# Loading the first-layer expert bias into four partitions and spreading it over all 128 with Vector-engine shuffles

A Trainium2 kernel in raw Bass for eight cores, reviewed for correctness before it was run.

## The reference

~~~python
import numpy as np
import jax
import jax.numpy as jnp
def _softmax(x, axis=-1):
    return jax.nn.softmax(x, axis=axis)
def _gelu(x):
    return jax.nn.gelu(x, approximate=True)
def _silu(x):
    return jax.nn.silu(x)
def _sigmoid(x):
    return jax.nn.sigmoid(x)
def _layernorm(x, axis=-1, eps=1e-5):
    m = jnp.mean(x, axis=axis, keepdims=True)
    v = jnp.var(x, axis=axis, keepdims=True)
    return (x - m) / jnp.sqrt(v + eps)
def _scatter_add(tgt, idx, src, axis=0):
    return tgt.at[idx].add(src)
def _segment_sum(src, seg, n):
    return jax.ops.segment_sum(src, seg, n)
kernel_name = 'mk_prb_d1_jaxref_1024_58c630'
def setup_inputs(seed: int = 0):
    np.random.seed(seed)
    _w = jnp.asarray
    def _L0_attn_setup():
        import math
        import jax, jax.numpy as jnp
        import numpy as np
        N_HEADS = 16
        D_EMBED = 1024
        key = jax.random.key(seed)
        ks = jax.random.split(key, 5)
        b, l, d = (2, 2048, D_EMBED)
        return {'x': jax.random.normal(ks[0], (b, l, d), dtype=jnp.float32), 'w_in': jax.random.normal(ks[1], (3 * d, d), dtype=jnp.float32) * 0.02, 'b_in': jax.random.normal(ks[2], (3 * d,), dtype=jnp.float32) * 0.02, 'w_out': jax.random.normal(ks[3], (d, d), dtype=jnp.float32) * 0.02, 'b_out': jax.random.normal(ks[4], (d,), dtype=jnp.float32) * 0.02}
    _L0_attn_in = _L0_attn_setup()
    def _L0_ffn_setup():
        import jax, jax.numpy as jnp
        import numpy as np
        TOP_K = 2
        key = jax.random.key(seed)
        ks = jax.random.split(key, 6)
        B, T, H, E, F = (2, 2048, 1024, 8, 4096)
        s = 0.02
        return {'hidden_states': jax.random.normal(ks[0], (B, T, H), dtype=jnp.float32), 'router_w': jax.random.normal(ks[1], (E, H), dtype=jnp.float32) * s, 'w1': jax.random.normal(ks[2], (E, F, H), dtype=jnp.float32) * s, 'b1': jax.random.normal(ks[3], (E, F), dtype=jnp.float32) * s, 'w2': jax.random.normal(ks[4], (E, H, F), dtype=jnp.float32) * s, 'b2': jax.random.normal(ks[5], (E, H), dtype=jnp.float32) * s}
    _L0_ffn_in = _L0_ffn_setup()
    _d = {
        "L0_attn_x": _L0_attn_in["x"],
        "L0_attn_w_in": _L0_attn_in["w_in"],
        "L0_attn_b_in": _L0_attn_in["b_in"],
        "L0_attn_w_out": _L0_attn_in["w_out"],
        "L0_attn_b_out": _L0_attn_in["b_out"],
        "L0_ffn_router_w": _L0_ffn_in["router_w"],
        "L0_ffn_w1": _L0_ffn_in["w1"],
        "L0_ffn_b1": _L0_ffn_in["b1"],
        "L0_ffn_w2": _L0_ffn_in["w2"],
        "L0_ffn_b2": _L0_ffn_in["b2"],
    }
    _x0 = _d["L0_attn_x"]
    _d["L0_attn_x"] = jax.random.normal(jax.random.fold_in(jax.random.key(seed), 1), (8, 2048, 1024), dtype=_x0.dtype)
    del _x0
    return _d
def reference(L0_attn_x, L0_attn_w_in, L0_attn_b_in, L0_attn_w_out, L0_attn_b_out, L0_ffn_router_w, L0_ffn_w1, L0_ffn_b1, L0_ffn_w2, L0_ffn_b2):
    def _L0_attn_ref(x, w_in, b_in, w_out, b_out):
        import math
        import jax, jax.numpy as jnp
        import numpy as np
        N_HEADS = 16
        D_EMBED = 1024
        b, l, d = x.shape
        h = N_HEADS
        scale = 1.0 / math.sqrt(d // h)
        x_proj = (x @ w_in.T + b_in).reshape(b, l, h, -1)
        q, k, v = jnp.split(x_proj, 3, axis=-1)
        att = jnp.einsum('blhd,bmhd->blmh', q, k) * scale
        att = jax.nn.softmax(att, axis=2)
        opt = jnp.einsum('blmh,blhd->blhd', att, v).reshape(b, l, d)
        return opt @ w_out.T + b_out
    def _L0_ffn_ref(hidden_states, router_w, w1, b1, w2, b2):
        import jax, jax.numpy as jnp
        import numpy as np
        TOP_K = 2
        x = hidden_states
        router_logits = jnp.einsum('bth,eh->bte', x, router_w)
        topk_values, topk_indices = jax.lax.top_k(router_logits, TOP_K)
        topk_weights = jax.nn.softmax(topk_values.astype(jnp.float32), axis=-1).astype(x.dtype)
        h1 = jnp.einsum('bth,efh->btef', x, w1) + b1
        h1 = jax.nn.gelu(h1, approximate=False)
        expert_outputs = jnp.einsum('btef,ehf->bteh', h1, w2) + b2
        gather_idx = topk_indices[..., None]
        topk_expert_outputs = jnp.take_along_axis(expert_outputs, gather_idx, axis=2)
        mixed_output = jnp.sum(topk_expert_outputs * topk_weights[..., None], axis=2)
        return mixed_output
    x = L0_attn_x
    xn = _layernorm(x, axis=-1)
    x = x + _L0_attn_ref(xn, L0_attn_w_in, L0_attn_b_in, L0_attn_w_out, L0_attn_b_out) + _L0_ffn_ref(xn, L0_ffn_router_w, L0_ffn_w1, L0_ffn_b1, L0_ffn_w2, L0_ffn_b2)
    return x
~~~

## The kernel before

This version passed the check below.

Parts that the change does not touch are left out, as marked.

~~~python
import numpy as np
import concourse.bass as bass
import concourse.mybir as mybir
from concourse.bass_utils import run_bass_kernel_spmd
F32 = mybir.dt.float32
BF16 = mybir.dt.bfloat16
I32 = mybir.dt.int32
U32 = mybir.dt.uint32
AF = mybir.ActivationFunctionType
ALU = mybir.AluOpType
AX = mybir.AxisListType.X
T = 2048
D = 1024
NH = 16
E = 8
F = 4096
NTT = 16
NR = 32
NT = 39
NP = 8
RING = 9
PIECE = 1024
GT = 3
NG = NT // GT
GH = 4
NGH = (NT + GH - 1) // GH
NHL = 3
EPS = 1e-5
NXB = 15
MERGES = (0, 0, 0, 0, 0, 0, 0, 0, 0, 0, 1, 2, 1, 2, 1, 2)
ROUND = 1.5 * 2.0 ** 23
RANK_END = (16, 33, NT, NT, NT, NT, NT, NT)
def build_nc():
    nc = bass.Bass("TRN2", target_bir_lowering=False)
    def ext(name, shape, kind="ExternalInput", dtype=F32):
        return nc.dram_tensor(name, shape, dtype, kind=kind).ap()
# ... lines 37 to 42 left out
    d_w2 = ext("w2p", [E, NP, 4, 128, PIECE])
    d_b1 = ext("b1p", [8, E * 512])
    d_iden = ext("iden", [128, 128])
    d_misc = ext("misc", [128, 200])
# ... lines 47 to 63 left out
    wr = [at("wr%d" % i, RING * 1024, BF16, o_wr[i]) for i in range(4)]
    b1s = [at("b1s%d" % i, E * 512, F32, o_b1 + i * 16384) for i in range(2)]
    hb = [at("hb%d" % i, 512, F32, o_stg + i * 2048) for i in range(3)]
    hg = [at("hg%d" % i, 512, BF16, o_stg + 6144 + i * 1024) for i in range(3)]
    hts = [at("hts%d" % i, GT * 512, BF16, o_stg + 9216 + i * 3072) for i in range(3)]
    def o_bx(c, a):
        return o_wr[c] + (0 if c % 2 and a == 3 else (1 + c % 2 + 2 * a) * 2048)
    bx = [at("bx%d" % i, 1024, F32, o_bx(*divmod(i, 4))) for i in range(NTT)]
    xb = [at("xb%d" % i, 1024, F32, o_xt + 7 * 2048 + i * 4096) for i in range(NTT)]
# ... lines 73 to 108 left out
    idx = small("idx", 40, I32)
    o_h0 = pos_small[0]
    o_vr = [o + c % 2 * 2048 for c, o in enumerate(o_wr)]
    vr = [at("vr%d" % c, 8 * PIECE, BF16, o_vr[c]) for c in range(4)]
    hld = [at("hld%d" % i, GH * 512, BF16, o) for i, o in enumerate(
        (o_h0, o_wr[0] + 8 * 2048, o_wr[2] + 8 * 2048))]
    assert o_h0 + GH * 1024 <= 229344
    misc = small("misc_sb", 200, BF16)
    rout, bvc, tri = misc[:, 0:64], misc[:, 64:72], misc[:, 72:200]
    ones = small("ones", 128, BF16)
    cst = small("cst_sb", 193, F32)
    w8, io8, tix, cp = cst[:, 0:8], cst[:, 8:16], cst[:, 16:56], cst[:, 56:64]
    i128, pidx = cst[:, 64:192], cst[:, 192:193]
    Mb = small("Mb", 128, BF16)
    eps = small("eps", 1, F32)
    bst = [small("bst%d" % i, 12, F32) for i in range(3)]
    mv = [small("mv%d" % i, 2, F32) for i in range(3)]
    lv = [small("lv%d" % i, 1, F32) for i in range(3)]
    rs = [small("rs%d" % i, 1, F32) for i in range(3)]
    mx1, mx2, f1, f2, dif, exd = [small(n, 16, F32) for n in ("mx1", "mx2", "f1", "f2", "dif", "exd")]
    ne, key, rk, bt, en, fe, it, ib, fb = [
        small(n, 8, F32) for n in ("ne", "key", "rk", "bt", "en", "fe", "it", "ib", "fb")]
    G = small("G", 64, F32)
    Gt = small("Gt", 64, F32)
    rt = small("rt", 40, F32)
    xp = small("xp", 40, F32)
    tau = small("tau", 40, F32)
    tauc = small("tauc", 40, F32)
    ixq = small("ixq", 48, F32)
    erf = small("erf", 8, F32)
    zf = small("zf", NR, F32)
    posf = small("posf", 32, F32)
    posd = small("posd", 32, F32)
    posm = small("posm", 32, F32)
    assert pos_small[0] <= 229344, pos_small[0]
    ps = nc.alloc_psum_tensor("ps", [128, 4096], F32).ap()
    bank = [ps[:, i * 512:(i + 1) * 512] for i in range(8)]
    lg = bank[2][:, 0:128]
    tot = bank[2][:, 128:256]
    ixp = bank[2][:, 256:352]
    pre = bank[7][:, 0:128]
    pair = [ps[:, 5 * 512:7 * 512], ps[:, 0:1024]]
    quad = [ps[:, i * 1024:(i + 1) * 1024] for i in (3, 0, 1, 2)]
    wmp = ps[:, 0:1024].bitcast(BF16)
    sem = nc.alloc_semaphore
    s_id0 = sem("identity_landed")
    s_mi = sem("small_weights_landed")
    s_cst = sem("constants_landed")
    s_wv = sem("wv_landed")
    s_wo = sem("wo_landed")
    s_x = [sem("x%d_landed" % i) for i in range(NTT)]
    s_xst = [sem("xn%d_stored" % i) for i in range(NXB)]
    s_xs = [sem("xs%d_landed" % i) for i in range(NG)]
    s_b2 = sem("b2_landed")
    s_b1 = [sem("b1%d_landed" % i) for i in range(2)]
    s_w = [sem("w1_%d_landed" % i) for i in range(RING)]
    s_v = [sem("w2_%d_landed" % i) for i in range(8)]
    s_bs = [sem("base%d_stored" % i) for i in range(NTT)]
    s_hs = [sem("h%d_stored" % i) for i in range(3)]
    s_hl = [sem("h%d_landed" % i) for i in range(NHL)]
    s_zs = [sem("z%d_scattered" % i) for i in range(4)]
    s_zl = [sem("z%d_landed" % i) for i in range(NTT)]
    s_os = sem("out_stored")
    s_tr = sem("xn_transposed")
    s_lg = sem("logits_done")
    s_mg = sem("wm_done")
    s_wt = sem("wmap_transposed")
    s_rt = sem("counts_done")
    s_ix = sem("rows_summed")
    s_op = sem("attention_done")
    s_tx = sem("xs_transposed")
    s_mm = sem("ffn_tile_done")
    s_tp = sem("h_transposed")
    s_xf = sem("xnF_evicted")
    s_me = sem("wm_evicted")
    s_wE = sem("wmap_evicted")
    s_ip = sem("row_parts_done")
    s_ln = sem("ln_done")
    s_rs = sem("rstd_done")
    s_ex = sem("exp_done")
    s_xe = sem("xt_evicted")
    s_ge = sem("gelu_done")
    s_dv = sem("dve_step")
    s_ms = sem("memsets_done")
    s_vr = sem("var_done")
    s_xn = sem("xn_done")
    s_lc = sem("logits_copied")
    s_df = sem("top2_diff_done")
    s_M = sem("choices_done")
    s_wm = sem("bias_weights_done")
    s_er = sem("ranks_done")
    s_th = sem("tile_hot_done")
    s_oh = sem("slot_hot_done")
    s_id = sem("rows_done")
    s_tb = sem("tables_done")
    s_oe = sem("base_added")
    s_hb = sem("bias_added")
    s_hc = sem("hT_copied")
    s_yv = sem("y_cleared_by_v")
    s_ya = sem("y_added")
    s_cm = sem("combined")
    s_yz = sem("y_cleared")
    def ring_slot(i):
        return [w[:, i * PIECE:(i + 1) * PIECE] for w in wr]
    def tile_no(p, t):
        return p * NT + t
    def drop(eng, *values):
        for a in values:
            eng.free_register(eng.to_reg(a))
    def x_tile(t):
        return xt[:, t * 1024:(t + 1) * 1024]
    def y_tile(t):
        return yt[:, t * 1024:(t + 1) * 1024]
    def piece_free(q):
        p, r = divmod(q - RING, 8)
        return tile_no(p, RANK_END[r])
    with nc.Block() as blk:
        @blk.gpsimd
        def _(g):
            g.dma_start(iden, d_iden).then_inc(s_id0, 16)
            g.dma_start(misc, d_misc).then_inc(s_mi, 16)
            g.dma_start(bo[0:1, :], d_bo).then_inc(s_mi, 16)
            g.dma_start(brow[1:E + 1, :], d_b2).then_inc(s_b2, 16)
            g.dma_start(brow[E + 1:2 * E + 1, :], d_b2).then_inc(s_b2, 16)
            for c in range(4):
                g.dma_start(wv[:, c * 2048:(c + 1) * 2048].rearrange("p (c n) -> p c n", c=2),
                            d_wv[c * 256:(c + 1) * 256].rearrange("(c p) n -> p c n", p=128)
                            ).then_inc(s_wv, 16)
            for c in range(4):
                g.dma_start(wo[:, c * 2048:(c + 1) * 2048].rearrange("p (c n) -> p c n", c=2),
                            d_wo[c * 256:(c + 1) * 256].rearrange("(c p) n -> p c n", p=128)
                            ).then_inc(s_wo, 16)
            regs = [g.alloc_register("er%d" % r) for r in range(8)]
            def load(d_w, parts, landed, p, r, which=range(4)):
                e = g.snap(regs[r], min_val=0, max_val=E - 1)
                at_e = e * (NP * 4 * 128 * PIECE)
                for i in which:
                    g.dma_start(parts[i], d_w[bass.ds(e, 1), p, i].rearrange("a p n -> p (a n)")
                                ).then_inc(landed, 16)
                    k = p * 4 + i
                    if k:
                        at_i = at_e + k * 128 * PIECE
                        drop(g, at_i * 4, at_i)
                    else:
                        drop(g, at_e * 4)
                drop(g, at_e, e)
            def load_piece(q):
                load(d_w1, ring_slot(q % RING), s_w[q % RING], q // 8, q % 8)
            def load_piece2(P, r, which=range(4)):
                i = (r + 1) % 8
                load(d_w2, [a[:, i * PIECE:(i + 1) * PIECE] for a in vr], s_v[r], P, r, which)
            def gather_x(t):
                if t >= 7 and t % 2 == 1:
                    g.wait_ge(s_bs[(t - 7) // 2], 16)
                g.indirect_dma_start(
                    out=x_tile(t), out_offset=None, in_=d_xn,
                    in_offset=bass.IndirectOffsetOnAxis(ap=idx[:, t:t + 1].bitcast(U32), axis=0)
                ).then_inc(s_xs[t // GT], 16)
            g.wait_ge(s_er, 1)
            g.reg_load(regs, er[0:1, 0:8])
            g.wait_ge(s_tr, NTT)
            for b in range(NXB):
                g.wait_ge(s_xst[b], 16 * ((NTT - b + NXB - 1) // NXB))
            load_piece(0)
            load_piece(1)
            g.wait_ge(s_id, 1)
            for t in range(7):
                gather_x(t)
            g.wait_ge(s_tb, 1)
            for q in (2, 3, 4):
                load_piece(q)
                for t in range(8 * q - 9, 8 * q - 1):
                    gather_x(t)
            for t in range(31, NT):
                gather_x(t)
            for q in (5, 6, 7, 8):
                load_piece(q)
            for q in range(RING, 8 * NP):
                g.wait_ge(s_mm, piece_free(q))
                load_piece(q)
            for t in range(NT + 1):
                for r in range(8):
                    if t == (RANK_END[r - 1] if r else 0):
                        g.wait_ge(s_mm, tile_no(NP - 1, t))
                        load_piece2(0, r, (0, 2))
                    if t == RANK_END[r]:
                        g.wait_ge(s_mm, tile_no(NP - 1, t))
                        load_piece2(0, r, (1, 3))
                if t >= 2 and t % 2 == 0:
                    g.wait_ge(s_mm, tile_no(NP - 1, t))
                    g.memset(y_tile(t // 2 - 1), 0.0).then_inc(s_yz, 1)
            for P in range(1, NP):
                for r in range(8):
                    g.wait_ge(s_mm, NP * NT + tile_no(P - 1, RANK_END[r]))
                    load_piece2(P, r)
            for t in range(NR):
                g.wait_ge(s_ya, tile_no(NP - 1, min(t + 8, NT)))
                g.indirect_dma_start(
                    out=d_z, out_offset=bass.IndirectOffsetOnAxis(
                        ap=zidx[:, t:t + 1].bitcast(U32), axis=0),
                    in_=y_tile(t), in_offset=None,
                    bounds_check=2 * T - 1, oob_is_err=False).then_inc(s_zs[t // 8], 16)
        @blk.sync
        def _(sy):
            sy.dma_start(cst, d_cst).then_inc(s_cst, 16)
            def load_b1(p):
                sy.dma_start(b1s[p % 2], d_b1[p:p + 1, :].to_broadcast([128, E * 512])
                             ).then_inc(s_b1[p % 2], 16)
            def load_h(m):
                P, j = divmod(m, NGH)
                n = min(GH, NT - j * GH) * 512
                sy.dma_start(hld[m % NHL][:, 0:n], d_h[P, :, j * GH * 512:j * GH * 512 + n]
                             ).then_inc(s_hl[m % NHL], 16)
            def store_xn(i):
                sy.wait_ge(s_xn, i + 1)
                sy.dma_start(d_xn[i * 128:(i + 1) * 128, :], xnb[i % NXB]).then_inc(s_xst[i % NXB], 16)
            for i in range(NTT):
                if i == 6:
                    sy.wait_ge(s_wv, 16 * 4)
                if i == 10:
                    sy.wait_ge(s_wo, 16 * 4)
                sy.dma_start(xb[i], d_x[i * 128:(i + 1) * 128, :]).then_inc(s_x[i], 16)
            for i in range(NTT):
                store_xn(i)
            for i in range(NTT):
                sy.wait_ge(s_oe, i + 1)
                sy.dma_start(d_base[i * 128:(i + 1) * 128, :], xb[i]).then_inc(s_bs[i], 16)
                if i == 3:
                    sy.wait_ge(s_mg, 16)
                    load_b1(0)
            sy.wait_ge(s_op, NTT)
            load_b1(1)
            for p in range(8):
                for j in range(NG):
                    m = p * NG + j
                    if m == NP * NG - 1:
                        sy.wait_ge(s_mm, NP * NT)
                        for i in range(1, NHL):
                            load_h(i)
                    sy.wait_ge(s_hc, GT * (m + 1))
                    sy.dma_start(d_h[p, :, j * GT * 512:(j + 1) * GT * 512], hts[m % 3]
                                 ).then_inc(s_hs[m % 3], 16)
                    if j == 0 and 1 <= p < 7:
                        sy.wait_ge(s_hb, tile_no(p, 0))
                        load_b1(p + 1)
                    if j == 0 and p == 7:
                        for b in range(3):
                            sy.wait_ge(s_hs[b], 16 * ((NG - b + 2) // 3))
                        load_h(0)
            for m in range(NHL, NP * NGH):
                if m == (NP - 1) * NGH:
                    for b in range(3):
                        sy.wait_ge(s_hs[b], 16 * ((NP * NG - b + 2) // 3))
                P, j = divmod(m - NHL, NGH)
                sy.wait_ge(s_mm, NP * NT + tile_no(P, min(GH * (j + 1), NT)))
                load_h(m)
            for i in range(NTT):
                sy.wait_ge(s_bs[i], 16)
            def load_base(i):
                sy.dma_start(bx[i], d_base[i * 128:(i + 1) * 128, :]).then_inc(s_x[i], 16)
            for i in range(0, NTT, 4):
                load_base(i)
            sy.wait_ge(s_mm, 2 * NP * NT)
            for i in range(NTT):
                if i % 4:
                    load_base(i)
            for i in range(4):
                sy.wait_ge(s_zs[i], 16 * 8)
            for i in range(NTT):
                sy.dma_start(yt[:, i * 2048:(i + 1) * 2048].rearrange("p (k n) -> p k n", k=2),
                             d_z.rearrange("(k t) n -> t k n", k=2)[i * 128:(i + 1) * 128]
                             ).then_inc(s_zl[i], 16)
            for i in range(NTT):
                sy.wait_ge(s_cm, i + 1)
                sy.dma_start(d_out[i * 128:(i + 1) * 128, :], bx[i]).then_inc(s_os, 16)
            sy.wait_ge(s_os, 16 * NTT)
        @blk.scalar
        def _(s):
            s.wait_ge(s_ms, 1)
            s.wait_ge(s_cst, 16)
            def evict_m(g):
                dblk, j = divmod(g, 2)
                s.wait_ge(s_mg, g + 1)
                s.activation(wm[:, dblk * 1024 + j * 512:dblk * 1024 + (j + 1) * 512],
                             bank[3 + g % 2], AF.Identity).then_inc(s_me, 1)
            def rstd(tt):
                s.wait_ge(s_vr, tt + 1)
                if tt >= 3:
                    s.wait_ge(s_xn, tt - 2)
                s.activation(lv[tt % 3], mv[tt % 3][:, 1:2], AF.Ln, bias=eps).then_inc(s_ln, 1)
                s.wait_ge(s_ln, tt + 1)
                s.activation(rs[tt % 3], lv[tt % 3], AF.Exp, scale=-0.5).then_inc(s_rs, 1)
            rstd(0)
            rstd(1)
            for tt in range(NTT):
                if tt + 2 < NTT:
                    rstd(tt + 2)
                s.wait_ge(s_tr, tt + 1)
                s.activation(
                    xnF_all[:, :, 5 * 1024:9 * 1024].rearrange("p a (c t) -> p a c t", c=2)[
                        :, :, :, tt * 128:(tt + 1) * 128],
                    bank[tt % 2].bitcast(BF16).rearrange("p (a c t) -> p a c t", a=4, c=2),
# ... lines 411 to 442 left out
        def _(v):
# ... lines 444 to 472 left out
            def over_e(a):
                return a.unsqueeze(2).to_broadcast([128, 16, 8])
            def over_t(a):
                return a.unsqueeze(1).to_broadcast([128, 16, 8])
            Lc, tm, m1, m2, L2, sA, sB, pr = scr
            v.wait_ge(s_cst, 16)
# ... lines 479 to 515 left out
            Gtv = Gt.rearrange("p (a b) -> p a b", a=8)
            step(v.tensor_tensor(Gv, key.unsqueeze(1).to_broadcast([128, 8, 8]),
                                 key.unsqueeze(2).to_broadcast([128, 8, 8]), ALU.is_gt))
            step(v.tensor_tensor(Gtv, Gv, ne.unsqueeze(1).to_broadcast([128, 8, 8]), ALU.mult))
            step(v.reduce_sum(bt, Gtv, axis=AX))
            step(v.reduce_sum(rk, Gv, axis=AX))
            Gt1 = Gt[0:1].rearrange("p (a b) -> p a b", a=8)
            step(v.tensor_tensor(Gt1, rk[0:1].unsqueeze(1).to_broadcast([1, 8, 8]),
                                 io8[0:1].unsqueeze(2).to_broadcast([1, 8, 8]), ALU.is_equal))
            step(v.tensor_tensor(Gt1, Gt1, io8[0:1].unsqueeze(1).to_broadcast([1, 8, 8]), ALU.mult))
            step(v.reduce_sum(erf[0:1], Gt1, axis=AX))
            v.tensor_copy(er[0:1], erf[0:1]).then_inc(s_er, 1)
            v.wait_ge(s_wm, 1)
            step(v.tensor_tensor(pr, cum, tots, ALU.subtract))
            step(v.tensor_tensor(pr, pr, pre, ALU.add))
            step(v.tensor_tensor(te_view(pr), te_view(pr), over_t(bt), ALU.add))
            for k, m in ((0, m1), (1, m2)):
                step(v.tensor_tensor(tm, m, pr, ALU.mult))
                step(v.reduce_sum(posf[:, k * 16:(k + 1) * 16], te_view(tm), axis=AX))
            step(v.tensor_scalar(posd, posf, 1.0 / 128, -63.5 / 128, ALU.mult, ALU.add))
            step(v.tensor_scalar(posd, posd, ROUND, ROUND, ALU.add, ALU.subtract))
            step(v.scalar_tensor_tensor(posm, posd, -128.0, posf, ALU.mult, ALU.add))
            for k in range(2):
                v.tensor_tensor(th[k],
                                posd[:, k * 16:(k + 1) * 16].unsqueeze(2).to_broadcast([128, 16, NR]),
                                tix[:, 0:NR].unsqueeze(1).to_broadcast([128, 16, NR]),
                                ALU.is_equal).then_inc(s_th, 1)
            for k in range(2):
                v.wait_ge(s_th, k + 1)
                v.tensor_tensor(idp_part(k, 0), th[k],
                                tix[:, 0:16].unsqueeze(2).to_broadcast([128, 16, NR]), ALU.mult
                                ).then_inc(s_oh, 1)
                v.tensor_tensor(oh[k].rearrange("p (i s) -> p i s", i=16),
                                posm[:, k * 16:(k + 1) * 16].unsqueeze(2).to_broadcast([128, 16, 128]),
                                i128.unsqueeze(1).to_broadcast([128, 16, 128]),
                                ALU.is_equal).then_inc(s_oh, 1)
            step(v.tensor_tensor(en, bt, ne, ALU.add))
            step(v.tensor_scalar(fe, bt, 1.0 / 128, -63.5 / 128, ALU.mult, ALU.add))
            step(v.tensor_scalar(fe, fe, ROUND, ROUND, ALU.add, ALU.subtract))
            step(v.tensor_scalar(it, en, 1.0 / 128, 63.5 / 128, ALU.mult, ALU.add))
            step(v.tensor_scalar(it, it, ROUND, ROUND, ALU.add, ALU.subtract))
            step(v.tensor_tensor(it, it, fe, ALU.subtract))
            step(v.scalar_tensor_tensor(it, ne, 0.0, it, ALU.is_gt, ALU.mult))
            step(v.tensor_tensor(Gtv, Gv, it.unsqueeze(1).to_broadcast([128, 8, 8]), ALU.mult))
            step(v.reduce_sum(ib, Gtv, axis=AX))
            step(v.tensor_tensor(it, ib, it, ALU.add))
            step(v.tensor_tensor(fb, fe, ib, ALU.subtract))
            cmp = wide[:, 0:320].rearrange("p (t e) -> p t e", t=40)
            prod = wide[:, 320:640].rearrange("p (t e) -> p t e", t=40)
            def over_pairs(a):
                return a.unsqueeze(1).to_broadcast([128, 40, 8])
            step(v.tensor_tensor(cmp, over_pairs(it), tix.unsqueeze(2).to_broadcast([128, 40, 8]), ALU.is_le))
            step(v.reduce_sum(rt, cmp, axis=AX))
            step(v.tensor_scalar_min(rt, rt, 7.0))
            step(v.tensor_tensor(cmp, over_pairs(rk), rt.unsqueeze(2).to_broadcast([128, 40, 8]),
                                 ALU.is_equal))
            step(v.tensor_tensor(prod, cmp, over_pairs(fb), ALU.mult))
            step(v.reduce_sum(tau, prod, axis=AX))
            step(v.tensor_tensor(tau, tau, tix, ALU.add))
            step(v.tensor_scalar_min(tauc, tau, NR - 1.0))
            step(v.tensor_tensor(xp, tauc, tix, ALU.subtract))
            step(v.tensor_scalar_add(xp, xp, 7.0))
            lag = wide[:, 640:960].rearrange("p (d t) -> p d t", d=8)
            step(v.tensor_tensor(lag, xp.unsqueeze(1).to_broadcast([128, 8, 40]),
                                 io8.unsqueeze(2).to_broadcast([128, 8, 40]), ALU.is_equal))
            def add_x(i):
                v.wait_ge(s_op, i + 1)
                v.tensor_tensor(xb[i], pair[i % 2], xb[i], ALU.add).then_inc(s_oe, 1)
            add_x(0)
            v.wait_ge(s_ix, 1)
            step(v.tensor_copy(zf, ixp[:, NR:2 * NR]))
            rows = ixq[:, 7:7 + NR]
            step(v.scalar_tensor_tensor(rows, ixp[:, 0:NR], 128.0, zf, ALU.mult, ALU.add))
            ahead = bass.AP(tensor=ixq.tensor, offset=ixq.offset, ap=[ixq.ap[0], (1, 8), (1, 40)])
            pick = prod.rearrange("p t e -> p (t e)").rearrange("p (d t) -> p d t", d=8)
            step(v.tensor_tensor(pick, lag, ahead, ALU.mult))
            step(v.reduce_sum(xp, pick.rearrange("p d t -> p t d"), axis=AX))
            v.tensor_copy(idx, xp).then_inc(s_id, 1)
            step(v.scalar_tensor_tensor(zidx, ixp[:, 2 * NR:3 * NR], 2048.0, rows, ALU.mult, ALU.add))
            add_x(1)
            prod1 = prod[0:1]
            step(v.tensor_tensor(prod1, cmp[0:1], io8[0:1].unsqueeze(1).to_broadcast([1, 40, 8]), ALU.mult))
            step(v.reduce_sum(xp[0:1], prod1, axis=AX))
            step(v.tensor_scalar_mul(etab[0:1], xp[0:1], 512.0))
            step(v.tensor_scalar_mul(ytab[0:1], tauc[0:1], 1024.0))
            add_x(2)
            sl = wide[0:1, 320:640]
            ov = wide[0:1, 640:960]
            step(v.tensor_tensor(sl.rearrange("p (a t) -> p a t", a=8),
                                 rt[0:1].unsqueeze(1).to_broadcast([1, 8, 40]),
                                 cp[0:1].unsqueeze(2).to_broadcast([1, 8, 40]), ALU.add))
            step(v.tensor_scalar(ov, sl, float(RING), float(RING), ALU.is_ge, ALU.mult))
            step(v.tensor_tensor(sl, sl, ov, ALU.subtract))
            step(v.tensor_scalar_mul(tab[0:1, 0:320], sl, float(PIECE)))
            step(v.tensor_scalar(xp[0:1], rt[0:1], 7.0, 8.0, ALU.is_ge, ALU.mult))
            step(v.scalar_tensor_tensor(xp[0:1], rt[0:1], 1.0, xp[0:1], ALU.add, ALU.subtract))
            step(v.tensor_scalar_mul(tab[0:1, 320:360], xp[0:1], float(PIECE)))
            first, last = xp, rt
            step(v.tensor_tensor(prod, cmp, over_pairs(en), ALU.mult))
            step(v.reduce_sum(last, prod, axis=AX))
            step(v.tensor_tensor(prod, cmp, over_pairs(bt), ALU.mult))
            step(v.reduce_sum(first, prod, axis=AX))
            step(v.tensor_scalar_mul(tau, tau, 128.0))
            step(v.tensor_scalar_add(tau, tau, pidx))
            step(v.tensor_tensor(mask, tau, first, ALU.is_ge))
            step(v.tensor_tensor(first, last, tau, ALU.is_gt))
            v.tensor_tensor(mask, mask, first, ALU.mult).then_inc(s_tb, 1)
            for i in range(3, NTT):
                add_x(i)
            regs = [v.alloc_register("ex%d" % i) for i in range(4)]
            def copy_h(n):
                m = n // GT
                v.wait_ge(s_tp, n + 1)
                if m >= 3:
                    v.wait_ge(s_hs[m % 3], 16 * (m // 3))
                v.tensor_copy(hts[m % 3][:, (n % GT) * 512:(n % GT + 1) * 512],
                              bank[4 + n % 2].bitcast(BF16)[:, 0:512]).then_inc(s_hc, 1)
            v.wait_ge(s_tb, 1)
            for p in range(8):
                v.wait_ge(s_b1[p % 2], 16 * (p // 2 + 1))
                for t in range(NT):
                    n = tile_no(p, t)
                    if t % 4 == 0:
                        v.reg_load(regs, etab[0:1, t:t + 4])
                    e = v.snap(regs[t % 4], min_val=0, max_val=(E - 1) * 512)
                    v.wait_ge(s_mm, n + 1)
                    if n >= 3:
                        v.wait_ge(s_ge, n - 2)
                    v.tensor_tensor(hb[n % 3], bank[n % 4], b1s[p % 2][:, bass.ds(e, 512)],
                                    ALU.add).then_inc(s_hb, 1)
                    drop(v, e * 4 + (o_b1 + (p % 2) * 16384), e * 4, e)
                    if n >= 2:
                        copy_h(n - 2)
            copy_h(8 * NT - 2)
            copy_h(8 * NT - 1)
            zeroed = 19
            yregs = [v.alloc_register("yt%d" % i) for i in range(4)]
            for P in range(NP):
                for t in range(NT):
                    n = tile_no(P, t)
                    if n == 0:
                        v.wait_ge(s_yz, zeroed)
                    if n == 2 + 27 - zeroed:
                        v.wait_ge(s_ge, NP * NT)
                        v.wait_ge(s_tp, NP * NT)
                    if n == 2 + 29 - zeroed:
                        for b in range(3):
                            v.wait_ge(s_hs[b], 16 * ((NP * NG - b + 2) // 3))
                    if 2 <= n < 2 + NR - zeroed:
                        v.memset(y_tile(zeroed + n - 2), 0.0).then_inc(s_yv, 1)
                        v.wait_ge(s_yv, n - 1)
                    if t % 4 == 0:
                        v.reg_load(yregs, ytab[0:1, t:t + 4])
                    o = v.snap(yregs[t % 4], min_val=0, max_val=(NR - 1) * 1024)
                    y = yt[:, bass.ds(o, 1024)]
                    v.wait_ge(s_mm, NP * NT + n + 1)
                    if n:
                        v.wait_ge(s_ya, n)
                    v.scalar_tensor_tensor(y, quad[n % 4], mask[:, t:t + 1], y, ALU.mult, ALU.add
                                           ).then_inc(s_ya, 1)
                    drop(v, o * 4 + o_xt, o * 4, o)
            for i in range(NTT):
                z = yt[:, i * 2048:(i + 1) * 2048]
                v.wait_ge(s_x[i], 32)
                v.wait_ge(s_zl[i], 16)
                step(v.scalar_tensor_tensor(bx[i], z[:, 0:1024], gate[:, i:i + 1], bx[i],
                                            ALU.mult, ALU.add))
                v.scalar_tensor_tensor(bx[i], z[:, 1024:2048], gate[:, 16 + i:17 + i], bx[i],
                                       ALU.mult, ALU.add).then_inc(s_cm, 1)
        @blk.tensor
        def _(t):
            t.wait_ge(s_id0, 16)
            def transpose_xn(tt):
                t.wait_ge(s_xn, tt + 1)
                if tt >= 2:
                    t.wait_ge(s_xf, tt - 1)
                for c in range(8):
                    i = t.transpose(bank[tt % 2].bitcast(BF16)[:, c * 128:(c + 1) * 128],
                                    xnb[tt % NXB][:, c * 128:(c + 1) * 128], iden)
                i.then_inc(s_tr, 1)
            def logits(tt):
                if tt == 0:
                    t.wait_ge(s_mi, 16 * 2)
                t.wait_ge(s_xf, tt + 1)
                for c in range(8):
                    i = t.matmul(lg[:, tt * 8:(tt + 1) * 8], xnF(c, tt * 128, 128),
                                 rout[:, c * 8:(c + 1) * 8], start=(c == 0), stop=(c == 7))
                i.then_inc(s_lg, 1)
            def merge(g):
                dblk, j = divmod(g, 2)
                if g == 0:
                    t.wait_ge(s_wv, 16 * 4)
                    t.wait_ge(s_wo, 16 * 4)
                if g >= 2:
                    t.wait_ge(s_me, g - 1)
                for c in range(8):
                    i = t.matmul(bank[3 + g % 2],
                                 wv[:, c * 1024 + dblk * 128:c * 1024 + (dblk + 1) * 128],
                                 wo[:, c * 1024 + j * 512:c * 1024 + (j + 1) * 512],
                                 start=(c == 0), stop=(c == 7))
                i.then_inc(s_mg, 1)
            def merge_bias():
                t.wait_ge(s_me, 16)
                for j in range(2):
                    for c in range(8):
                        t.matmul(bank[3 + j][0:1, :], bvc[:, c:c + 1],
                                 wo[:, c * 1024 + j * 512:c * 1024 + (j + 1) * 512],
                                 start=(c == 0), stop=False)
                    i = t.matmul(bank[3 + j][0:1, :], ones[0:1, 0:1], bo[0:1, j * 512:(j + 1) * 512],
                                 start=False, stop=True)
                i.then_inc(s_mg, 1)
            def attention(i):
                if i == 0:
                    t.wait_ge(s_me, 17)
                    t.wait_ge(s_b2, 32)
                    t.wait_ge(s_wE, 1)
                    t.wait_ge(s_xf, NTT)
                if i >= 2:
                    t.wait_ge(s_oe, i - 1)
                for j in range(2):
                    for c in range(8):
                        t.matmul(pair[i % 2][:, j * 512:(j + 1) * 512], xnF(c, i * 128, 128),
                                 wm[:, c * 1024 + j * 512:c * 1024 + (j + 1) * 512],
                                 start=(c == 0), stop=False)
                    m = t.matmul(pair[i % 2][:, j * 512:(j + 1) * 512],
                                 wmap[0:17, i * 128:(i + 1) * 128],
                                 brow[0:17, j * 512:(j + 1) * 512], start=False, stop=True)
                m.then_inc(s_op, 1)
            for tt in range(NTT):
# ... lines 745 to 768 left out
            for k in (1, 0):
                w = (2 + k) * NR
                for i in range(16):
                    m = t.matmul(ixp[:, 0:w], oh[k][:, i * 128:(i + 1) * 128], idp[k][:, i * w:(i + 1) * w],
                                 start=(k == 1 and i == 0), stop=(k == 0 and i == 15))
            m.then_inc(s_ix, 1)
            for i in range(2, NTT):
# ... lines 776 to 799 left out
            def weights_landed(p, k):
                if k % 4 == 0 and k < 32:
                    q = 8 * p + k // 4
                    t.wait_ge(s_w[q % RING], 64 * (q // RING + 1))
# ... lines 804 to 807 left out
            for p in range(8):
                for k in range(NT):
                    n = tile_no(p, k)
                    if p == 0 and k + 2 < NT:
                        transpose_xs(k + 2)
                    w = slot(p, k)
# ... lines 814 to 827 left out
            for P in range(NP):
                for k in range(NT):
                    n = tile_no(P, k)
                    m = P * NGH + k // GH
                    w = slot(NP, k)
                    if k % 4 == 0 and k < 32:
                        t.wait_ge(s_v[k // 4], 64 * (P + 1))
                    if k % GH == 0:
# ... lines 836 to 853 left out
_CACHE = {}
def _prep(inputs):
# ... lines 856 to 875 left out
    b1p = np.ascontiguousarray(b1.reshape(E, 8, 512).transpose(1, 0, 2)).reshape(8, E * 512)
    row = np.concatenate([8.0 - np.arange(8), np.arange(8), np.arange(40),
                          (-np.arange(NP)) % RING, np.arange(128)])
    cst = np.concatenate([np.broadcast_to(row, (128, 192)), np.arange(128)[:, None]], axis=1).astype(np.float32)
    return dict(wv=wv, wo=wo, bo=bo, b2=b2, w1p=w1p, w2p=w2p, b1p=b1p,
                iden=iden, misc=misc, cst=cst)
# ... lines 882 to 891 left out
~~~

## The change

Each FFN pass needs one 4096-element bias row in every partition. The DMA used to write the row 128 times. It now writes it only to partitions 0, 32, 64 and 96, which cuts that DMA's SBUF writes to a thirty-second. The Vector engine then copies the first partition of each 32-partition group over its group, in place, one expert slice of 512 at a time. The slices for pass 0 go between the last base additions, and those for pass p+1 go into iterations 16 to 23 of pass p, so that each buffer is ready before its pass begins.

~~~diff
--- before.py
+++ after.py
@@ -200,8 +200,9 @@
     s_th = sem("tile_hot_done")
     s_oh = sem("slot_hot_done")
     s_id = sem("rows_done")
     s_tb = sem("tables_done")
+    s_bb = sem("b1_spread")
     s_oe = sem("base_added")
     s_hb = sem("bias_added")
     s_hc = sem("hT_copied")
     s_yv = sem("y_cleared_by_v")
@@ -311,9 +312,9 @@
         @blk.sync
         def _(sy):
             sy.dma_start(cst, d_cst).then_inc(s_cst, 16)
             def load_b1(p):
-                sy.dma_start(b1s[p % 2], d_b1[p:p + 1, :].to_broadcast([128, E * 512])
+                sy.dma_start(b1s[p % 2][0:128:32, :], d_b1[p:p + 1, :].to_broadcast([4, E * 512])
                              ).then_inc(s_b1[p % 2], 16)
             def load_h(m):
                 P, j = divmod(m, NGH)
                 n = min(GH, NT - j * GH) * 512
@@ -619,10 +620,17 @@
             step(v.tensor_scalar_add(tau, tau, pidx))
             step(v.tensor_tensor(mask, tau, first, ALU.is_ge))
             step(v.tensor_tensor(first, last, tau, ALU.is_gt))
             v.tensor_tensor(mask, mask, first, ALU.mult).then_inc(s_tb, 1)
+            def spread_b1(p, e):
+                if e == 0:
+                    v.wait_ge(s_b1[p % 2], 16 * (p // 2 + 1))
+                row = b1s[p % 2][:, e * 512:(e + 1) * 512]
+                v.stream_shuffle(row, row, [0] * 32).then_inc(s_bb, 1)
             for i in range(3, NTT):
                 add_x(i)
+                if i >= NTT - E:
+                    spread_b1(0, i - (NTT - E))
             regs = [v.alloc_register("ex%d" % i) for i in range(4)]
             def copy_h(n):
                 m = n // GT
                 v.wait_ge(s_tp, n + 1)
@@ -631,9 +639,9 @@
                 v.tensor_copy(hts[m % 3][:, (n % GT) * 512:(n % GT + 1) * 512],
                               bank[4 + n % 2].bitcast(BF16)[:, 0:512]).then_inc(s_hc, 1)
             v.wait_ge(s_tb, 1)
             for p in range(8):
-                v.wait_ge(s_b1[p % 2], 16 * (p // 2 + 1))
+                v.wait_ge(s_bb, E * (p + 1))
                 for t in range(NT):
                     n = tile_no(p, t)
                     if t % 4 == 0:
                         v.reg_load(regs, etab[0:1, t:t + 4])
@@ -645,8 +653,10 @@
                                     ALU.add).then_inc(s_hb, 1)
                     drop(v, e * 4 + (o_b1 + (p % 2) * 16384), e * 4, e)
                     if n >= 2:
                         copy_h(n - 2)
+                    if 16 <= t < 16 + E and p + 1 < NP:
+                        spread_b1(p + 1, t - 16)
             copy_h(8 * NT - 2)
             copy_h(8 * NT - 1)
             zeroed = 19
             yregs = [v.alloc_register("yt%d" % i) for i in range(4)]
~~~

## The check

The check is the build for the chip, then a run in the instruction-level simulator with its race detector on. The run must end, and the outputs must be finite and agree with the reference within bounds. The ways it can end:

A. it passes
B. a data race: two accesses to the same memory (SBUF, PSUM or DRAM) that nothing orders, a PSUM bank conflict among them
C. a semaphore race: a wait that different increments can meet, or an increment or clear that is not ordered with a wait and can change what the wait sees
D. deadlock or hang: instructions wait on each other for ever, whether the build finds the cycle, the simulator stops, or the run times out
E. NaN or inf turns up in an output or on the way
F. wrong values: finite, but they differ from the reference by more than the check allows
G. a read of memory that was never written or still holds another tile's data, or an access out of bounds
H. the build refuses the kernel: no space, an operand or instruction that the hardware rules do not allow, or a check of the builder such as low-precision accumulation
I. the chip stops the program with an error

## The review, before the run

**Waits against the loads (risk of a hang).** `spread_b1(p, 0)` waits for `s_b1[p % 2]` at `16 * (p // 2 + 1)`.
- Pass 0: the wait sits after `add_x(8)`. Sync issues `load_b1(0)` at `i == 3`, which needs `s_oe` 4 and `s_mg` 16. Vector has finished `add_x(3)` by then, and attention could not have started before all merges, so nothing circles.
- Pass 1: `load_b1(1)` follows `sy.wait_ge(s_op, NTT)`. Vector reaches its wait at p=0, t=16, after every `add_x`.
- Passes 2 to 7: `load_b1(p + 1)` is issued in pass p at `j == 0`. It needs `s_hc` at 39p+3 and `s_hb` at 39p. At t=16 Vector has already issued `copy_h` through 39p+14, so both are met without the spread.

**Counts of `s_bb`.** In the prelude i runs 8..15, so e = 0..7 gives 8 increments. Each pass p = 0..6 adds 8 at t = 16..23. The top of pass p waits for `E * (p + 1)`: 8, 16, …, 64, exactly what was issued before it. Only Vector increments and waits on it, so no foreign increment can meet the wait.

**Semaphore `s_b1`.** Only one load is in flight per semaphore. `load_b1(p + 1)` is issued after `s_hb` reaches 39p. Those additions come after Vector's wait for the previous load of that buffer, so thresholds 16, 32, 48, 64 stay distinct. The DMA still adds 16 with four partitions.

**Reuse of `b1s`.** The DMA for p+1 overwrites the buffer of p-1. The wait on `s_hb` covers all reads of pass p-1. Those reads sit behind `v.wait_ge(s_bb, E * p)`, so the older shuffles are complete too. The new shuffle writes 124 partitions that the DMA no longer touches. It comes after `s_b1`, and so inherits the order sync established against every earlier user of those bytes. Slices e = 1..7 have no wait of their own but follow e = 0 on the same in-order engine.

**Shuffle to addition.** The additions read at a runtime offset. All eight slices are complete by the `s_bb` wait at the top of the pass, so no choice of expert can reach an unspread slice.

**Second phase.** `yt` runs over the `b1` area, and Vector clears tiles 19 and up. By then `copy_h(8 * NT - 1)` has waited for the last transpose, which depends on the last bias addition. No shuffle is issued after pass 6.

**Uninitialised reads (least trusted place).** The shuffle's input covers all 128 partitions, while the DMA fills four. On first use the other 124 hold old bytes. The allocation lines are not shown. Sizes and gates point to 16384-byte bf16 weights: `wv` under `b1s0` (gate `s_mg` 16) and `wm` (or `wo`) under `b1s1` (gate `s_op` 16). Both are written in all partitions and ordered before the read. Pairs of ordinary bf16 weights read as fp32 are finite, and mask 0 discards them anyway. Later passes find old bias values.

**Shuffle semantics.** The Trainium skill's GPSIMD Engine Reference says that `STREAM_SHUFFLE` permutes and broadcasts, and that free routing across quadrants needs at most 32 active partitions. Here each 32-partition group reads only its own first partition, which the DMA filled. Input and output are the same AP, so each column is read before it is replaced. Data stays fp32, so values are unchanged.

**Build.** `[0:128:32, :]` steps partitions in dim 0 of a DMA destination. The Trainium skill's DMA page faults only later dims that step partitions. The one-row-step rule is for compute operands, and the shuffle and addition keep step one. Source and destination are both [4, 4096]. The shown code allocates 152 semaphores; the core has 256, of which some are reserved. The shuffle uses static addresses, so the register dropping is untouched.

**PSUM.** No bank is added or reordered.

Chances: A 86, B 3, C 1, D 2, E 1, F 2, G 2, H 3, I 0.
Forecast: A.

## The result

The version read memory that it had not written, or went out of bounds.

~~~text
RuntimeError: Attempt to read data for sbuf tensor b1s0_49 (id: 12) accessed memory that's potentially conflicting with
  - wv_sb_108 (line 60, 
~~~

## The repair

A later version passed the same check. Against the failing version:

~~~diff
--- before.py
+++ after.py
@@ -203,18 +203,19 @@
     s_tb = sem("tables_done")
     s_bb = sem("b1_spread")
     s_oe = sem("base_added")
     s_hb = sem("bias_added")
     s_hc = sem("hT_copied")
     s_yv = sem("y_cleared_by_v")
     s_ya = sem("y_added")
     s_cm = sem("combined")
     s_yz = sem("y_cleared")
+    s_bz = sem("b1_cleared")
     def ring_slot(i):
         return [w[:, i * PIECE:(i + 1) * PIECE] for w in wr]
     def tile_no(p, t):
         return p * NT + t
     def drop(eng, *values):
         for a in values:
             eng.free_register(eng.to_reg(a))
     def x_tile(t):
         return xt[:, t * 1024:(t + 1) * 1024]
@@ -274,22 +275,27 @@
             load_piece(1)
             g.wait_ge(s_id, 1)
             for t in range(7):
                 gather_x(t)
             g.wait_ge(s_tb, 1)
             for q in (2, 3, 4):
                 load_piece(q)
                 for t in range(8 * q - 9, 8 * q - 1):
                     gather_x(t)
+                if q == 2:
+                    g.wait_ge(s_mg, 16)
+                    g.memset(b1s[0], 0.0).then_inc(s_bz, 1)
             for t in range(31, NT):
                 gather_x(t)
             for q in (5, 6, 7, 8):
                 load_piece(q)
+            g.wait_ge(s_op, NTT)
+            g.memset(b1s[1], 0.0).then_inc(s_bz, 1)
             for q in range(RING, 8 * NP):
                 g.wait_ge(s_mm, piece_free(q))
                 load_piece(q)
             for t in range(NT + 1):
                 for r in range(8):
                     if t == (RANK_END[r - 1] if r else 0):
                         g.wait_ge(s_mm, tile_no(NP - 1, t))
                         load_piece2(0, r, (0, 2))
                     if t == RANK_END[r]:
@@ -328,22 +334,22 @@
                     sy.wait_ge(s_wv, 16 * 4)
                 if i == 10:
                     sy.wait_ge(s_wo, 16 * 4)
                 sy.dma_start(xb[i], d_x[i * 128:(i + 1) * 128, :]).then_inc(s_x[i], 16)
             for i in range(NTT):
                 store_xn(i)
             for i in range(NTT):
                 sy.wait_ge(s_oe, i + 1)
                 sy.dma_start(d_base[i * 128:(i + 1) * 128, :], xb[i]).then_inc(s_bs[i], 16)
-                if i == 3:
-                    sy.wait_ge(s_mg, 16)
+                if i == 8:
+                    sy.wait_ge(s_bz, 1)
                     load_b1(0)
-            sy.wait_ge(s_op, NTT)
+            sy.wait_ge(s_bz, 2)
             load_b1(1)
             for p in range(8):
                 for j in range(NG):
                     m = p * NG + j
                     if m == NP * NG - 1:
                         sy.wait_ge(s_mm, NP * NT)
                         for i in range(1, NHL):
                             load_h(i)
                     sy.wait_ge(s_hc, GT * (m + 1))
~~~

## Which parts matter

Each of these was run through the same check:

- only the part of the repair at lines 212 to 212 (from `def ring_slot(i):`) of the failing version: read memory that it had not written, or went out of bounds, as before
- the repair without its part at lines 283 to 283 (from `for t in range(31, NT):`) of the failing version: deadlocked ("DeadlockException: Deadlock detected! / simulate(): machine quiescent with 5 timeline(s) still parked — deadlock: /   core 0 I-13399: parked on SemWait { wait: SyncWait { sync_type: semaphore, id: 245, ant_name: Some("base_added"), wait_mode: sem_ge_imm, wait_value: Some(10), wait_reg: None }, receive_overhead_ns: 12 }")
- the repair without its part at lines 287 to 287 (from `for q in range(RING, 8 * NP):`) of the failing version: deadlocked ("DeadlockException: Deadlock detected! / simulate(): machine quiescent with 5 timeline(s) still parked — deadlock: /   core 0 I-14189: parked on SemWait { wait: SyncWait { sync_type: semaphore, id: 247, ant_name: Some("hT_copied"), wait_mode: sem_ge_imm, wait_value: Some(10), wait_reg: None }, receive_overhead_ns: 12 }")
- the repair without its part at lines 337 to 340 (from `if i == 3:`) of the failing version: failed with a data race ("RaceCondition: Single-core race (core 0) / WRITE(b1s0_49) without proper synchronization with prior op WRITE(b1s0_49) that updates b10_landed to 16, but this WRITE only waited on b10_landed >= 0. The prior op is SDMA packets on HWDGE queue of SP (qSPDynamicHW) engines 0,1,2,3 (#37 on engine 0). / Prior Instruction I-3750 :  SP DMACopy out=[dt.float32@b1s0_49_set:[[131072, 4], [1, 4096]]] in=[dt.float32@b1p_set:[[0, 4], [1, 4096]]] queue=qSPDynamicHW mode=Copy oob_is_err=True cce_op=AluOpType.bypass single_packet=False ant_dge_precooked=False  update:S[b1")

## Why

**The fault.** Before the change, one DMA wrote `b1s[p % 2]` in all 128 partitions. The new load writes `b1s[p % 2][0:128:32, :]`, that is, partitions 0, 32, 64 and 96. The spreading step then takes `row = b1s[p % 2][:, e * 512:(e + 1) * 512]` as its input, which is all 128 partitions.

On first use, 124 of those partitions have not been written as `b1s`. They share addresses with an earlier tile. The tool names both: a read of `b1s0_49` conflicts with `wv_sb_108`. `wv` was loaded into every partition for the merges, so those bytes still belong to it.

The printed message does not show the reading instruction, but the code leaves one candidate. The bias additions come after `v.wait_ge(s_bb, E * (p + 1))`, so the first read of `b1s[0]` is `spread_b1(0, 0)`, right after `add_x(8)`. The mask `[0] * 32` decides which lanes are used, but the operand still covers them all, and the read is refused.

**The repair.** GpSimd clears `b1s[0]` after `g.wait_ge(s_mg, 16)`, when all merges have finished reading `wv`. It clears `b1s[1]` after `g.wait_ge(s_op, NTT)`. Sync issues each first load only after `s_bz` reaches 1 or 2. The 124 partitions then hold zeros written as `b1s` before the shuffle reads them. The foreign read is really gone, though the mask means the cleared values were never meant to reach a result.

**The runs of parts.**
- The `s_bz` declaration alone fails as before.
- Without the first memset, sync's wait for 1 at `i == 8` can be met only by the `b1s[1]` memset, which follows the gathers. Gather 25 waits for `s_bs[9]`, stored by sync at i = 9, after that wait. Vector sits in `spread_b1(0, 0)`, before `add_x(9)`, so `s_oe` stays at 9. The printed wait for 10 fits `attention(11)`.
- Without the second memset, sync stops at `sy.wait_ge(s_bz, 2)`, ahead of every `d_h` store. Vector's `copy_h(9)` waits for `s_hs[0]` at 16, the first of those stores. `s_hc` stays at 9, which fits the printed wait for 10; the line that waits for 10 is not printed.
- Without the sync part, the load keeps its old place and nothing orders it with the memset. The tool reports two unordered writes of `b1s0_49`.

The memsets and the waits are therefore needed together. The two deadlocks come from a wait left without its increment.

**The move from `i == 3` to `i == 8`.** By the code it is not needed for order. The first memset needs `s_tb`, `s_mg` and `s_bs[0]` to `s_bs[3]`, all reachable with sync parked after store 3. The move lets base stores 4 to 8 go out ahead of the wait, and 8 is the last safe trip, since `add_x(9)` follows the shuffle that waits for the load. The wait on `s_bz` at `i == 3` was not tried (not run); `i == 8` is the placement in the version that passes.

**Unrelated.** The `s_bb` counts, the strided DMA destination, the in-place shuffle and the pass schedule are the same in the version that passes.

**Not settled.** No run shows whether the first read of `b1s[1]` would also be refused, because the failing run stopped at `b1s[0]`. The tile under `b1s[1]` is not printed.

## On a chip

Probably only the checker objects: by the mask `[0] * 32` each group takes its first partition, which the DMA did write, and the old `wv` bytes are overwritten by the same shuffle after the merges have finished with them. This rests on the code and on the repaired version passing with zeros in those lanes. No chip run is shown, and no skill page describes a hardware check on which tile owns SBUF bytes.

## The review in hindsight

The review found the place and even the right neighbour, "`wv` under `b1s0`", and called it the least trusted. It then closed the suspicion with: "Both are written in all partitions and ordered before the read. Pairs of ordinary bf16 weights read as fp32 are finite, and mask 0 discards them anyway."

That answers whether the bytes could spoil a value. It does not ask whether the simulator allows bytes of another tile to be read through `b1s` at all. Being written as `wv` was taken as good enough. The choice G covers exactly memory that "still holds another tile's data", and it received 2.

Two lines of the change show it before any run: the destination `b1s[p % 2][0:128:32, :]` and the input `b1s[p % 2][:, e * 512:(e + 1) * 512]`. The first use reads 128 partitions of which 4 were written under that name, and the printed code has no other write to `b1s` in between.

The semaphore and ordering work held up: the spread, its counts and its schedule are unchanged in the version that passes.

## What to carry to other kernels

When a change narrows a write, compare it with the full operand of each later read, not with the lanes a mask finally uses. If the buffer shares addresses with an earlier tile, the partitions left out still belong to that tile on first use, until they are written under the buffer's own name, and the simulator refuses a read such as this shuffle's even where the values would be discarded. A clearing memset added for this must be ordered after the last use of the earlier tile, which it overwrites, and, where it also covers bytes that the DMA fills, before that DMA; left unordered, the accesses race. Each new wait must also have its increment where the issuing queue can reach it without waiting on the waiter.
